# A change to a kernel

A Trainium2 kernel in raw Bass. Each change is traced through the code before it is run; then its result is given, and at the end why.

## The inputs

From the reference program:

~~~python
kernel_name = 'mk_adaln_d1_jaxref_r4_5d569c'
~~~

The reference program's inputs, by name, type and shape:

~~~text
L0_attn_x: float32 [4, 2048, 256]
L0_attn_head_dim_mask: int32 [128]
L0_attn_w_q: float32 [256, 128]
L0_attn_w_k: float32 [256, 128]
L0_attn_w_v: float32 [256, 128]
L0_attn_w_o: float32 [128, 256]
L0_ffn_shared_gate: float32 [512, 256]
L0_ffn_shared_up: float32 [512, 256]
L0_ffn_shared_down: float32 [256, 512]
L0_ffn_gate_w: float32 [8, 256, 512]
L0_ffn_up_w: float32 [8, 256, 512]
L0_ffn_down_w: float32 [8, 512, 256]
L0_ffn_router_w: float32 [8, 256]
L0_ffn_routing_bias: float32 [8]
L0_c: float32 [4, 256]
L0_wmod: float32 [256, 1536]
~~~

## The kernel

This version passes the check below. Parts that the changes do not touch are left out, as marked.

~~~python
from contextlib import ExitStack
from itertools import chain
import numpy as np
import concourse.bass as bass
from concourse import mybir
F32 = mybir.dt.float32
F32R = mybir.dt.float32r
BF16 = mybir.dt.bfloat16
I32 = mybir.dt.int32
U32 = mybir.dt.uint32
ALU = mybir.AluOpType
ACT = mybir.ActivationFunctionType
AX_X = mybir.AxisListType.X
P = 128
# ... lines 15 to 17 left out
def product(pe, out, l_hi, l_lo, r_hi, r_lo, first=True, last=True):
# ... lines 19 to 21 left out
def hold(eng, d, semaphore, value):
    eng.wait_ge(semaphore, value)
    eng.sem_inc(d.passed, 1)
def attention_phase(nc, d, x, cT_in, wmod, wqkv, wo, mask, router_w, router_bias):
    NB, S, H = x.shape
    D = P
    HC = H // P
    NT = S // P
    GQ = 256
    NG = S // GQ
    ALL = NB * NG
# ... lines 33 to 37 left out
    with ExitStack() as ctx:
        sb = lambda n, s, t: ctx.enter_context(nc.sbuf_tensor(n, s, t))
        sem = lambda n: ctx.enter_context(nc.semaphore(n))
# ... lines 41 to 43 left out
        y_bank = ctx.enter_context(nc.psum_tensor("y_bank", [P, 512], F32))
        rows, ident = d.mod_rows, d.ident
# ... lines 46 to 108 left out
        x_mm, vt_done, hT_hi_done, hT_lo_done = sem("x_mm"), sem("vt_done"), sem("hT_hi_done"), sem("hT_lo_done")
# ... lines 110 to 115 left out
        y_mm, x1_done = sem("y_mm"), sem("x1_done")
# ... lines 117 to 158 left out
        def _(sp):
            def chunk(m):
# ... lines 161 to 168 left out
            def store_piece(i):
                sp.wait_ge(piece_split, 2 * i + 2)
                o = W * (i % 3)
                for part, src in enumerate((piece_hi[:].bitcast(F32), piece_raw[:])):
                    sp.dma_start(d.w_parts[i // 3, :, part, o:o + W], src).then_inc(piece_out, 16)
# ... lines 174 to 183 left out
            sp.dma_start(d.bias[:], router_bias.to_broadcast([P, d.E])).then_inc(d.router_loaded, 16)
# ... lines 185 to 211 left out
        def _(pool):
            d.set_constants(pool)
            def reciprocal_deviation(m):
                pool.wait_ge(stats_done, 4 * m + 4)
                pool.tensor_scalar(veps[:, m % 3, :], mv[:, m % 3, :, 1], EPS, None, ALU.add).then_inc(rstd_done, 1)
# ... lines 217 to 219 left out
            def normalise(m):
                pool.wait_ge(rstd_done, 2 * m + 2)
                for t in range(2):
                    pool.tensor_scalar(XS[:, m % 3, t, :], XS[:, m % 3, t, :], mv[:, m % 3, t, 0:1],
                                       rstd[:, m % 3, t:t + 1], ALU.subtract, ALU.mult).then_inc(xhat_done, 1)
# ... lines 225 to 229 left out
            def bounded(gate, n):
                pool.tensor_scalar(sign[:], gate, 0.0, 2.0, ALU.is_ge, ALU.mult).then_inc(row_fix, 1)
# ... lines 232 to 234 left out
                pool.tensor_tensor(gate, gate, sign[:], ALU.mult).then_inc(row_fix, 1)
                pool.wait_ge(row_fix, n + 3)
                pool.tensor_scalar(gate, gate, FLOOR, None, ALU.max).then_inc(row_fix, 1)
                pool.wait_ge(row_fix, n + 4)
                pool.tensor_tensor(gate, gate, sign[:], ALU.mult).then_inc(row_fix, 1)
                pool.wait_ge(row_fix, n + 5)
            def output_weights(b):
                if b >= 2:
                    pool.wait_ge(y_mm, NG * (b - 1))
                pool.tensor_tensor(wo_gated[:], wo_masked[:], rows[:, b, 0:H], ALU.mult).then_inc(wo_split, 1)
# ... lines 245 to 258 left out
            pool.tensor_scalar(row_buf[:, 1, 0:H], row_buf[:, 1, 0:H], 1.0, None, ALU.add).then_inc(row_fix, 1)
# ... lines 260 to 289 left out
        def _(act):
            def turned(m):
# ... lines 292 to 294 left out
                for c in range(HC):
                    act.activation(vt[:, m % 2, GQ * c:GQ * c + GQ], x_home(m)[:, GQ * c:GQ * c + GQ], ACT.Identity,
                                   scale=mod_cols[:, 1, c, m // NG:m // NG + 1],
                                   bias=mod_cols[:, 0, c, m // NG:m // NG + 1]).then_inc(vt_done, 1)
            def rows_high(m):
                act.wait_ge(vt_done, 2 * m + 2)
# ... lines 301 to 382 left out
        def _(pe):
            def turn_rows(m):
                if m > NG:
                    pe.wait_ge(vq_lo_done, 2 * m)
                elif m >= 2:
                    pe.wait_ge(vt_done, 2 * m - 2)
# ... lines 389 to 452 left out
            def scores(G, c, h):
                b = G // NG
                if c == 0 and h == 0:
                    pe.wait_ge(k_lo_done, NG * (b + 1))
                    pe.wait_ge(vq_lo_done, 2 * G + 2)
                if G == 0 and c == 0 and h == 1:
                    pe.wait_ge(vq_lo_done, 2 * NG)
                for j in range(2):
                    o = PAIR * h + 512 * j
                    mm = product(pe, s_pair[h][:, 512 * j:512 * j + 512],
                                 qT_hi[:, G % QS, P * c:P * c + P], qT_lo[:, G % QS, P * c:P * c + P],
                                 kT_hi[b % 2][:, o:o + 512], kT_lo[b % 2][:, o:o + 512])
                    mm.then_inc(s_mm, 1)
# ... lines 466 to 490 left out
            def project(G):
# ... lines 492 to 494 left out
                if has_m(G + 1 + NG + 1):
                    pe.wait_ge(vt_done, 2 * (G + 1 + NG + 2))
# ... lines 497 to 501 left out
                mm.then_inc(y_mm, 1)
# ... lines 503 to 537 left out
        def _(dve):
# ... lines 539 to 545 left out
            def normalise(m):
                dve.wait_ge(rstd_done, 2 * m + 2)
                for t in range(2):
                    dve.tensor_scalar(XS[:, m % 3, t, :], XS[:, m % 3, t, :], mv[:, m % 3, t, 0:1],
                                      rstd[:, m % 3, t:t + 1], ALU.subtract, ALU.mult).then_inc(xhat_done, 1)
# ... lines 551 to 559 left out
            def values_queries_low(m):
# ... lines 561 to 565 left out
                dve.scalar_tensor_tensor(out=lo, in0=vq_home(m)[:, GQ:2 * GQ], scalar=SCALE, in1=hi.bitcast(F32),
                                         op0=ALU.mult, op1=ALU.subtract).then_inc(vq_lo_done, 1)
            statistics(0)
            dve.wait_ge(silu_c, 1)
            dve.tensor_scalar(ce[:], ce[:], 1.0, None, ALU.add).then_inc(silu_c, 1)
# ... lines 571 to 573 left out
            dve.tensor_tensor(cT[:], cT[:], ce[:], ALU.mult).then_inc(silu_c, 1)
# ... lines 575 to 579 left out
            dve.tensor_scalar(mod_cols[:, 1], cols[:, 1], 1.0, None, ALU.add).then_inc(mod_fix, 1)
# ... lines 581 to 591 left out
            dve.tensor_scalar(wo_masked[:], wo_raw, mask_f[:], None, ALU.mult).then_inc(w_split, 1)
# ... lines 593 to 619 left out
            def denominators(G):
                dve.wait_ge(exp_done, 4 * G + 4)
                dve.tensor_reduce(den[:, G % 2, :], esum[:, G % 2, :, :], AX_X, ALU.add).then_inc(den_done, 1)
# ... lines 623 to 627 left out
            def residual(G):
                dve.wait_ge(y_mm, G + 1)
                dve.wait_ge(den_done, 2 * G + 2)
                dve.wait_ge(xr_in[G % 3], 16 * (G // 3 + 1))
                for c in range(2):
                    tile = XR[:, G % 3, c, :]
                    dve.scalar_tensor_tensor(out=tile, in0=y_bank[:, H * c:H * c + H],
                                             scalar=rden[:, G % 2, c:c + 1], in1=tile,
                                             op0=ALU.mult, op1=ALU.add).then_inc(x1_done, 1)
# ... lines 637 to 689 left out
def inside(n, count):
    return not isinstance(n, int) or 0 <= n < count
def gated_blocks(ctx, nc, d, tag, count, H, I):
    HC, IC = H // P, I // P
# ... lines 694 to 696 left out
    sem = lambda n: ctx.enter_context(nc.semaphore(f"{tag}_{n}"))
    f.bank = [ctx.enter_context(nc.psum_tensor(f"{tag}_bank{i}", [P, 512], F32)) for i in range(8)]
    g_bank, u_bank, a_bank, x_bank = f.bank[0:4]
    f.y_bank = f.bank[4:6]
# ... lines 701 to 707 left out
    f.y_mm, f.y_out = sem("y_mm"), sem("y_out")
    of_rows = lambda columns: x_bank[:, 0:P * columns].rearrange("p (c t) -> p c t", t=P)
    def pair_rows(t, k):
        return t[:, k // 2 % 2, :, k % 2, :]
    def both_rows(t, k):
        first = k // 2 % 2
        return t[:, first:3:2 - first, :, k % 2, :]
    def block_rows(t, par):
# ... lines 716 to 724 stand in the diff
        mm.then_inc(f.xT_mm, 1)
    def pe_turn_products(pe, m, j, par):
        pe.wait_ge(f.prod_done, m + 1)
        if inside(m - 1, count):
# ... lines 729 to 739 left out
    def pe_pair_gate_up(pe, m, k, weights, up_free, value, beside=iter(())):
# ... lines 741 to 744 left out
        for out, hi, lo, done in ((g_bank, *weights[0], f.gate_mm), (up_home(k), *weights[1], f.up_mm)):
            if done is f.up_mm and value > 0:
                pe.wait_ge(up_free, value)
            for i in range(HALF_IC):
                o = P * (HALF_IC * (k % 2) + i)
                for c in range(HC):
                    x_hi, x_lo = flat(xT_hi, c), flat(xT_lo, c)
                    w_hi, w_lo = hi(c)[:, o:o + P], lo(c)[:, o:o + P]
                    for n, (w, x) in enumerate(((w_hi, x_hi), (w_hi, x_lo), (w_lo, x_hi))):
# ... lines 754 to 757 left out
                        small = next(beside, None)
                        if small:
                            small()
    def pe_down(pe, m, par, weights, free, value):
        pe.wait_ge(f.aT_lo_done, m + 1)
        pe.wait_ge(free, value)
# ... lines 764 to 767 left out
        mm.then_inc(f.y_mm, 1)
    def pe_pair_down(pe, m, k, third, weights, parts=(0, 1)):
# ... lines 770 to 777 left out
        if parts[-1] == 1:
            mm.then_inc(f.y_mm, 1)
# ... lines 780 to 807 left out
    def dve_pair_products_low(dve, m, at):
        dve.wait_ge(f.aT_hi_done, m + 1)
        dve.tensor_tensor(aT_lo[:, at, :], prod[:], aT_hi[:, at, :].bitcast(F32),
                          ALU.subtract).then_inc(f.aT_lo_done, 1)
    def dve_products(dve, m, up):
# ... lines 813 to 816 left out
        dve.tensor_tensor(prod[:], silu_g[:], up[:, 0:I], ALU.mult).then_inc(f.prod_done, 1)
    f.pair_rows, f.up_home, f.u_bank = pair_rows, up_home, u_bank
    f.pe_turn_rows, f.pe_turn_products, f.pe_gate_up, f.pe_down = pe_turn_rows, pe_turn_products, pe_gate_up, pe_down
# ... lines 820 to 823 left out
    f.dve_products_low, f.dve_pair_products_low = dve_products_low, dve_pair_products_low
    return f
def join_statistics(dve, d, b):
# ... lines 827 to 831 left out
    dve.tensor_tensor(both, mean(0), mean(1), ALU.add).then_inc(d.moments, 1)
    dve.tensor_tensor(squares, second(0), second(1), ALU.add).then_inc(d.moments, 1)
    dve.wait_ge(d.moments, 5 * b + 3)
    dve.scalar_tensor_tensor(out=gap, in0=gap, scalar=(d.row - 4) / 4.0, in1=gap,
                             op0=ALU.mult, op1=ALU.mult).then_inc(d.moments, 1)
    dve.wait_ge(d.moments, 5 * b + 4)
    dve.tensor_tensor(squares, squares, gap, ALU.add).then_inc(d.moments, 1)
def deviations(pool, d, b):
    tb = slice(d.TB * b, d.TB * b + d.TB)
    pool.wait_ge(d.moments, 5 * b + 5)
    pool.tensor_scalar(d.mean_gap[:, tb], d.squares[:, tb], 1.0 / (d.row - 4), EPS, ALU.mult, ALU.add
# ... lines 843 to 845 left out
def offsets(dve, d, first, last):
    tb = slice(d.TB * first, d.TB * last + d.TB)
    dve.wait_ge(d.rstd_done, 2 * last + 2)
    dve.scalar_tensor_tensor(out=d.offset[:, tb], in0=d.mean_sum[:, tb], scalar=-0.5, in1=d.rstd[:, tb],
                             op0=ALU.mult, op1=ALU.mult).then_inc(d.offset_done, 1)
def keep_busy(pe, d, out, n):
    for _ in range(n):
        pe.matmul(out[:, 0:4 * P].rearrange("p (k n) -> p k n", k=4), d.before[:],
                  d.ones[:].unsqueeze(1).to_broadcast([P, 4, P]), start=True, stop=True)
def columns_of(parts, lo_at, o, n):
    return lambda c: parts[:, o + n * c:o + n * c + n], lambda c: parts[:, lo_at + o + n * c:lo_at + o + n * c + n]
def ffn_phase(nc, d, out):
    E, I, W, ROW = d.E, d.I, d.piece, d.row
    H = ROW - 4
    HC, IC = H // P, I // P
    NB, NT, TB = d.NB, d.NT, d.TB
    T = P * NT
    STEPS = d.steps
    ALL = STEPS + d.extra
    B = d.blocks
    NBLK = B - 1
    L0 = ALL + NBLK
    LATE = NT - ALL
    GROUPS = len(d.groups)
    GS = STEPS // GROUPS
# ... lines 871 to 877 stand in the diff
    with ExitStack() as ctx:
        sb = lambda n, s, t: ctx.enter_context(nc.sbuf_tensor(n, s, t))
        sem = lambda n: ctx.enter_context(nc.semaphore(n))
        f = gated_blocks(ctx, nc, d, "f", L0 + LATE, H, I)
# ... lines 882 to 885 left out
        SLOT = 2 * GS * ROW
        in_slot = lambda ap: ap.rearrange("p (s t h) -> p s t h", s=2, t=GS)
        of_two = lambda ap: ap.rearrange("p (a n) -> p a n", a=2)
        more = sb("more_rows", [P, 2 * SLOT], F32)
        h_rows = [in_slot(part[:, SLOT * i:SLOT * i + SLOT]) for part in (spare, more) for i in range(2)]
# ... lines 891 to 897 left out
        assert o + 6 * H <= 2 * SLOT
        rstd, offset = d.rstd, d.offset
        ride = sb("ride", [P, 2, 4], F32)
        is_first = sb("is_first", [P, 2], F32)
        score = sb("score", [P, 2], F32)
        goes_to = sb("goes_to", [P, 2, 1], I32)
        slots = d.w_all[:, 0, 0:SLOTS * C * H].bitcast(F32).rearrange("p (r t h) -> p r t h", r=SLOTS, t=C)
        three = lambda n, t=F32: sb(n, [P, GS, 2, E], t)
# ... lines 906 to 909 left out
        best1, code1, best2, code2, total, gap, place2 = (
            sb(n, [P, GS, 2], F32) for n in ("best1", "code1", "best2", "code2", "total", "gap", "place2"))
        base = sb("base", [P, GROUPS + 1, E], F32)
        place_i = sb("place_i", [P, 2, NT], I32)
        count = sb("count", [P, E], F32)
# ... lines 915 to 919 left out
        PLAN_GROUP = GROUPS - 3
# ... lines 921 to 930 left out
        single_done, vt_done = sem("single_done"), sem("f_vt_done")
        gy_done, biased_done = sem("gy_done"), sem("biased_done")
        logit_mm, logit_done, prob_done = sem("logit_mm"), sem("logit_done"), sem("prob_done")
        route, rank_mm, placed = sem("route"), sem("rank_mm"), sem("placed")
        sent = [sem(f"sent{i}") for i in range(RING)]
        free_known, padded, plan = sem("free_known"), sem("padded"), sem("plan")
        h_in = [sem("h_in0"), sem("h_in1")]
# ... lines 938 to 944 stand in the diff
        SCORED = CHOSEN + 6
        ROUTE = SCORED + 6
        PLAN = 20 + E - 1
# ... lines 948 to 954 stand in the diff
        def steps(eng, step):
            for j in range(4):
                step(j, j % 2)
            with eng.Fori(2, NBLK // 2 - 1) as i:
# ... lines 959 to 962 left out
        def both_halves(m, o):
            b = m // TB
            return rows[:, b:b + NB // 2 + 1:NB // 2, o:o + H]
        def rows_at(m):
            return h_rows[m // GS % RING][:, :, m % GS, 0:H]
        def local(m):
            return m if m < ALL else m - L0
        def third(m):
            return m % 3 if m < ALL else (m - L0 + 2) % 3
        def step_of(s):
            return STEPS + s if s < d.extra else L0 + s - d.extra
        def single_norm(s):
            return early_norm[:, s % 2, :] if s < d.extra else late_norm[:, s % 2, :]
        def single_vt(s):
            return early_vt[:, s % 2, :] if s < d.extra else late_vt[:, s % 2, :]
        def shared_count(m):
            return m + 1 if m < ALL else ALL + m - L0 + 1
# ... lines 980 to 982 left out
        def _(sp):
            sp.dma_start(rows[:, :, 0:H], d.mod_d.rearrange("o (b n) -> o b n", b=NB)[:, :, 3 * H:4 * H]
                         .to_broadcast([P, NB, H])).then_inc(gate_loaded, 16)
# ... lines 986 to 989 left out
            for semaphore, value in d.x1_stored:
                sp.wait_ge(semaphore, value)
            for b in range(NB):
                if b not in d.first_half:
                    d.load_rows(sp, b)
            sp.wait_ge(d.s_const, d.n_tables)
            sp.dma_start(d.x_rows[d.spare_row:d.spare_row + P * E, :].rearrange("(e p) h -> p e h", p=P),
# ... lines 997 to 1002 stand in the diff
                sp.dma_start(d.x_rows[ds(row, P), :], d.pad[:]).then_inc(padded, 16)
            for b in range(NB):
                sp.wait_ge(x_loaded[b], 16)
            sp.wait_ge(gate_loaded, 80)
            sp.wait_ge(plan, PLAN)
            sp.wait_ge(f.xT_mm, ALL)
            sp.wait_ge(gy_done, ALL)
            for i in range(2):
                sp.wait_ge(sent[i], ONCE * (GROUPS // RING))
            sp.wait_ge(d.w_ready, 16)
            for e in range(1, E):
                if e >= 2:
                    end = sp.value_load(d.ends_i[0:1, e - 2:e - 1], min_val=0, max_val=NBLK)
                    hold(sp, d, f.y_mm, end + ALL)
                for k in range(PIECES):
                    part, o = k % 2, PIECE * (k // 2)
                    sp.dma_start(d.w_all[:, e % 2, 3 * W * part + o:3 * W * part + o + PIECE].bitcast(F32),
# ... lines 1020 to 1041 stand in the diff
            deviations(pool, d, NB - 1)
            for g, (first, size) in enumerate(d.groups):
                pool.wait_ge(rows_ready, first + size)
                pool.wait_ge(placed, 2 * g + 2)
                for i in range(size):
                    for part in range(2):
                        n = STEPS * part + first + i
                        for k in range(2):
                            pool.indirect_dma_start(
                                d.x_rows, bass.IndirectOffsetOnAxis(ap=place_i[:, k, n:n + 1], axis=0),
                                h_rows[g % RING][:, part, i, :], None).then_inc(sent[g % RING], 16)
            pool.wait_ge(padded, 16 * (E + 1))
            pool.wait_ge(plan, PLAN)
            for i in range(RING):
                pool.wait_ge(sent[i], ONCE * (GROUPS // RING))
            def load(j, par):
                row = pool.value_load(d.table[0:1, 0, at(j)], min_val=0, max_val=d.all_rows - P)
                pool.dma_start(h[:, par, :], d.x_rows[ds(row, P), :]).then_inc(h_in[par], 16)
            def scatter(j, par):
                if inside(j - 1, NBLK):
# ... lines 1062 to 1068 stand in the diff
                    hold(pool, d, f.xT_mm, j + ALL + 1)
                    load(j + 2, par)
                if inside(j - 2, NBLK):
# ... lines 1072 to 1084 stand in the diff
                if m % TB == 0:
                    act.wait_ge(offset_done, m // TB + 1)
                    for k in (m // TB, m // TB + NB // 2):
                        act.wait_ge(x_loaded[k], 16)
                g = m // GS
                if m % GS == 0 and g >= RING:
                    act.wait_ge(sent[g % RING], ONCE * (g // RING))
                for part in range(2):
                    n = m + STEPS * part
                    act.activation(rows_at(m)[:, part, :], Z[:, d.home(n), :], ACT.Identity, scale=rstd[:, n:n + 1],
                                   bias=offset[:, n:n + 1]).then_inc(norm_done, 1)
            def normalise_single(s):
                if s >= 2:
                    act.wait_ge(f.xT_mm, step_of(s - 2) + 1)
                n = STEPS + s
                act.activation(single_norm(s), Z[:, d.home(n), :], ACT.Identity, scale=rstd[:, n:n + 1],
                               bias=offset[:, n:n + 1]).then_inc(single_done, 1)
            def single_high(s):
                m = step_of(s)
                b = (STEPS + s) // TB
# ... lines 1105 to 1109 left out
                for c in range(HC):
                    act.activation(single_vt(s)[:, P * c:P * c + P], x_bank[:, P * c:P * c + P], ACT.Identity,
                                   scale=d.mod_cols[:, 1, c, b:b + 1], bias=d.mod_cols[:, 0, c, b:b + 1]
                                   ).then_inc(vt_done, 1)
                act.wait_ge(vt_done, HC * s + HC)
# ... lines 1115 to 1121 left out
            for n in range(ALL):
                if n + 3 < STEPS:
                    normalise(n + 3)
                elif n + 3 < ALL:
# ... lines 1126 to 1136 left out
                if n < STEPS and n % GS == GS - 2:
                    act.wait_ge(logit_done, n // GS + 1)
                    act.activation(probs[:], logits[:], ACT.Sigmoid).then_inc(prob_done, 1)
            def output(j, par):
                act.wait_ge(f.y_mm, j + ALL + 1)
                act.wait_ge(told, 3 * j + 3)
# ... lines 1143 to 1161 left out
            for i in range(LATE):
# ... lines 1163 to 1170 left out
                else:
                    f.act_pair_products_high(act, m - 1, third(m - 1))
                if i + 2 < LATE:
                    single_high(s + 2)
                f.act_silu(act, m)
            f.act_pair_products_high(act, L0 + LATE - 1, third(L0 + LATE - 1))
        @block.tensor
        def _(pe):
            def router(n):
                def small(part, c, low):
                    x = (f.xT_lo if low else f.xT_hi)[:, 2 if part else n // 2 % 2, c, n % 2, :]
                    o = 4 * E * (n % GS) + 2 * E * part
# ... lines 1183 to 1186 left out
                    if part == 1 and c == HC - 1:
                        mm.then_inc(logit_mm, 1)
                order = [(0, False)] + [(c, True) for c in range(HC)] + [(c, False) for c in range(1, HC)]
                return iter([lambda part=part, c=c, low=low: small(part, c, low)
                             for part in range(2) for c, low in order])
# ... lines 1192 to 1203 left out
                mm.then_inc(rank_mm, 1)
            def turn(m):
                if m < STEPS:
                    ap = rows_at(m)
                    f.pe_turn_rows(pe, m, 2 * HC, lambda c: ap[:, c // HC, P * (c % HC):P * (c % HC) + P],
# ... lines 1209 to 1215 stand in the diff
            def down_block(j, par, weights):
                if inside(j - 2, NBLK):
                    f.pe_down(pe, j + ALL, par, weights, y_copied, j - 1)
                else:
                    f.pe_down(pe, j + ALL, par, weights, f.y_out, j + ALL - 1)
            def bank_free(m):
                if m >= L0 and m - 2 < L0:
                    pe.wait_ge(y_copied, m - ALL - 1)
                elif m >= 2:
                    pe.wait_ge(f.y_out, shared_count(m - 2))
# ... lines 1226 to 1230 left out
            def third_of(m):
                base = m - local(m)
                return lambda k: third(base + k)
# ... lines 1234 to 1239 left out
            for n in range(ALL):
                if n + 2 < ALL:
                    turn(n + 2)
                elif n + 1 == ALL:
                    turn_block(0, 0)
                if n % 2 and n >= 3:
                    down_pair(n - 3)
                if n + 1 < STEPS:
                    pe.wait_ge(f.xT_lo_done, n + 2)
                    if n and (n + 1) % GS == 0:
# ... lines 1250 to 1256 stand in the diff
                def columns(o, n):
                    return lambda c: d.w_all[:, ds(e & 1, 1), o + n * c:o + n * c + n]
                return [(columns(W * k, n), columns(3 * W + W * k, n)) for k, n in enumerate((I, I, H))]
            def experts(i):
# ... lines 1261 to 1263 left out
            def step(j, par):
# ... lines 1265 to 1267 left out
                if inside(j - 2, NBLK):
                    down_block(j - 2, par, weights_of(who[par]))
                elif inside(j - 1, NBLK):
                    down_pair(ALL - 2)
                if inside(j - 1, NBLK):
# ... lines 1273 to 1276 left out
                if inside(j + 1, NBLK):
# ... lines 1278 to 1280 left out
                if isinstance(j, int) and j >= NBLK - 2:
                    turn(L0 + j - (NBLK - 2))
            steps(pe, step)
            for i in range(LATE):
                m = L0 + i
# ... lines 1286 to 1289 left out
                if i + 2 < LATE:
# ... lines 1291 to 1293 left out
                if i == 1:
                    f.pe_pair_gate_up(pe, m, i, shared_weights, f.aT_lo_done, L0)
                else:
                    f.pe_pair_gate_up(pe, m, i, shared_weights, f.prod_done, m - 1 if i else m)
            last = L0 + LATE - 2
            for k in range(2):
                pe.wait_ge(f.aT_lo_done, last + k + 1)
# ... lines 1301 to 1305 left out
        def _(dve):
            def scale(m):
                dve.wait_ge(norm_done, 2 * m + 2)
                dve.tensor_tensor(rows_at(m), rows_at(m), both_halves(m, 2 * H),
                                  ALU.mult).then_inc(scaled_done, 1)
            def shift(m):
                dve.wait_ge(scaled_done, m + 1)
                dve.tensor_tensor(rows_at(m), rows_at(m), both_halves(m, H),
                                  ALU.add).then_inc(rows_ready, 1)
# ... lines 1315 to 1319 left out
            def add_logits(g):
                if g == 0:
                    dve.wait_ge(d.router_loaded, 32)
                dve.wait_ge(logit_mm, GS * (g + 1))
                parts = l_bank[:, 0:4 * E * GS].rearrange("p (q k e) -> p q k e", k=2, e=E)
                by_tile = lambda v: v[:, :, :, :].rearrange("p t s e -> p (t s) e")
                dve.tensor_tensor(by_tile(biased), parts[:, :, 0, :], bias[:].unsqueeze(1).to_broadcast([P, 2 * GS, E]),
                                  ALU.add).then_inc(biased_done, 1)
                dve.wait_ge(biased_done, g + 1)
                dve.tensor_tensor(by_tile(logits), parts[:, :, 1, :], by_tile(biased), ALU.add).then_inc(logit_done, 1)
            def gated(m):
                dve.wait_ge(f.y_mm, m + 1)
                if m == 0:
                    dve.wait_ge(gate_loaded, 80)
                dve.tensor_tensor(gys[m >= L0][:, m % 2, :], f.y_bank[m % 2][:, 0:H], rows[:, tile_of(m) // TB, 0:H],
                                  ALU.mult).then_inc(f.y_out, 1)
            def shared_out(m):
                dve.wait_ge(f.y_out, shared_count(m))
                z = Z[:, d.home(tile_of(m)), :]
                dve.tensor_tensor(z, gys[m >= L0][:, m % 2, :], z, ALU.add).then_inc(gy_done, 1)
# ... lines 1340 to 1352 left out
            def choose_first(g):
                if g == 0:
                    dve.wait_ge(d.s_const, d.n_tables)
                dve.wait_ge(prob_done, g + 1)
                routed(dve.tensor_reduce(two_d(best1), three_d(probs), AX_X, ALU.max))
                routed(dve.tensor_tensor(three_d(same), three_d(probs), wide(best1), ALU.is_equal))
                routed(dve.tensor_tensor(three_d(coded), three_d(same), codes, ALU.mult))
                routed(dve.tensor_reduce(two_d(code1), three_d(coded), AX_X, ALU.max))
                routed(dve.tensor_tensor(three_d(pick1), three_d(coded), wide(code1), ALU.is_equal))
                routed(dve.scalar_tensor_tensor(out=three_d(rest), in0=three_d(pick1), scalar=-4.0,
                                                in1=three_d(probs), op0=ALU.mult, op1=ALU.add))
            def choose_second(g):
                routed(dve.tensor_reduce(two_d(best2), three_d(rest), AX_X, ALU.max))
                routed(dve.tensor_tensor(three_d(same), three_d(rest), wide(best2), ALU.is_equal))
                routed(dve.tensor_tensor(three_d(coded), three_d(same), codes, ALU.mult))
                routed(dve.tensor_reduce(two_d(code2), three_d(coded), AX_X, ALU.max))
                routed(dve.tensor_tensor(three_d(pick2), three_d(coded), wide(code2), ALU.is_equal))
                routed(dve.tensor_tensor(three_d(chosen_bf), three_d(pick1), three_d(pick2), ALU.add))
                assert r[0] == ROUTE * g + CHOSEN
            def scores(g):
                first, size = d.groups[g]
                routed(dve.tensor_tensor(two_d(total), two_d(best1), two_d(best2), ALU.add))
                routed(dve.reciprocal(two_d(total), two_d(total)))
                routed(dve.tensor_tensor(two_d(gap), two_d(best1), two_d(best2), ALU.subtract))
                routed(dve.tensor_copy(riding(g, 0), in_group(d.tokens[:], first, size)))
                routed(dve.tensor_tensor(riding(g, 2), best2[:], total[:], ALU.mult))
                routed(dve.tensor_tensor(riding(g, 3), gap[:], total[:], ALU.mult))
                assert r[0] == ROUTE * g + SCORED
            def place(g):
                first, size = d.groups[g]
                dve.wait_ge(rank_mm, g + 1)
                cols = 2 * size * E
                routed(dve.tensor_tensor(three_d(slot), r_bank[:, 0:cols].rearrange("p (t e) -> p t e", e=E),
                                         base[:, g, :].unsqueeze(1).to_broadcast([P, 2 * size, E]), ALU.add))
                routed(dve.tensor_tensor(base[:, g + 1, :], r_bank[:, cols:cols + E], base[:, g, :], ALU.add))
                for k, (pick, to) in enumerate(((pick1, riding(g, 1)), (pick2, place2[:]))):
                    routed(dve.tensor_tensor(three_d(coded), three_d(slot), three_d(pick), ALU.mult))
                    routed(dve.tensor_reduce(to, coded[:], AX_X, ALU.add))
                    dve.tensor_copy(in_group(place_i[:, k, :], first, size), to).then_inc(placed, 1)
# ... lines 1392 to 1406 stand in the diff
                ins.then_inc(plan, 1)
                p[0] += 1
                dve.wait_ge(plan, p[0])
            def plan_ends():
                dve.wait_ge(sent[PLAN_GROUP % RING], ONCE * (PLAN_GROUP // RING + 1))
                op(dve.tensor_tensor(count[:], base[:, GROUPS, :], d.first_row[:, 0:E], ALU.subtract))
                op(dve.tensor_tensor(over, count[:].unsqueeze(2).to_broadcast([P, E, d.most]),
                                     c.limits[:].unsqueeze(1).to_broadcast([P, E, d.most]), ALU.is_gt))
                op(dve.tensor_reduce(nblocks[:], over, AX_X, ALU.add))
                op(dve.tensor_copy(ends[:], nblocks[:]))
                for e in range(1, E):
                    op(dve.tensor_tensor(ends[:, e:e + 1], ends[:, e - 1:e], nblocks[:, e:e + 1], ALU.add))
            def plan_experts():
                op(dve.memset(starts[:, 0:1], 0.0))
                op(dve.tensor_copy(starts[:, 1:E + 1], ends[:]))
                op(dve.scalar_tensor_tensor(out=moved[:], in0=starts[:], scalar=-float(P), in1=d.first_row[:, 0:E + 1],
                                            op0=ALU.mult, op1=ALU.add))
                op(dve.tensor_tensor(jump[:], moved[:, 1:E + 1], moved[:, 0:E], ALU.subtract))
                op(dve.tensor_tensor(behind, c.numbers[:].unsqueeze(2).to_broadcast([P, B, E]),
                                     ends[:].unsqueeze(1).to_broadcast([P, B, E]), ALU.is_ge))
                op(dve.memset(expert_of[:, 0:2], 0.0))
                op(dve.tensor_reduce(expert_of[:, 2:], behind[0:1, :, 0:E - 1], AX_X, ALU.add))
# ... lines 1429 to 1432 left out
                for k in (2, 1, 0):
                    op(dve.scalar_tensor_tensor(out=packed[:, k], in0=so_far, scalar=float(E), in1=digit[k],
                                                op0=ALU.mult, op1=ALU.add))
                    so_far = packed[:, k]
                op(dve.tensor_copy(d.table[:, 1, 0:B // 2], packed[:, 0]))
            def plan_rows():
                op(dve.tensor_tensor(behind, behind, jump[:].unsqueeze(1).to_broadcast([P, B, E]), ALU.mult))
                op(dve.tensor_reduce(moved_by[:], behind, AX_X, ALU.add))
                op(dve.tensor_tensor(d.block_rows[:], c.own_rows[:], moved_by[:], ALU.add))
                op(dve.tensor_copy(d.table[:, 0], d.block_rows[0:1]))
                op(dve.tensor_copy(d.ends_i[:], ends[0:1]))
                assert p[0] == PLAN, p[0]
            def rides(j, par):
                if inside(j - 2, NBLK):
                    dve.wait_ge(told, 3 * j - 3)
                dve.wait_ge(h_in[par], 16 * half(j, par) + 16)
                dve.tensor_copy(ride[:, par, :], h[:, par, H:H + 4]).then_inc(ride_done, 1)
            def tell(j, par):
                dve.wait_ge(ride_done, j + 1)
                if inside(j - 2, NBLK):
                    hold(dve, d, y_sent[par], 16 * half(j, par))
# ... lines 1454 to 1473 stand in the diff
            scale(1)
            shift(1)
            f.dve_both_low(dve, 0, 0)
            scale(2)
# ... lines 1478 to 1480 left out
            for n in range(ALL):
                if n == 2:
                    offsets(dve, d, NB - 1, NB - 1)
                if n + 3 < STEPS:
                    scale(n + 3)
                if n >= 3:
                    gated(n - 3)
                if n + 3 < STEPS:
                    shift(n + 3)
                if n >= 3:
                    shared_out(n - 3)
                if n >= 1:
                    f.dve_pair_products_low(dve, n - 1, third(n - 1))
                if n + 2 < STEPS:
                    f.dve_both_low(dve, n + 2, n + 2)
                elif n + 2 < ALL:
                    single_low(n + 2 - STEPS)
                elif n + 1 == ALL:
# ... lines 1499 to 1514 stand in the diff
                    gated(j + ALL - 3)
                if inside(j - 1, NBLK):
                    f.dve_products_low(dve, j + (ALL - 1), 1 - par)
                else:
                    f.dve_pair_products_low(dve, ALL - 1, third(ALL - 1))
                if inside(j + 1, NBLK):
                    f.dve_rows_low(dve, j + (ALL + 1), 1 - par)
                if not inside(j - 3, NBLK):
                    shared_out(j + ALL - 3)
                f.dve_products(dve, j + ALL, f.u_bank)
                if inside(j - 1, NBLK):
                    tell(j - 1, 1 - par)
                if inside(j + 1, NBLK):
                    rides(j + 1, 1 - par)
                if isinstance(j, int) and j >= NBLK - 2:
# ... lines 1530 to 1565 stand in the diff
    d.minus_half = sb("minus_half", [P, 16], F32)
    d.before = sb("before", [P, P], BF16)
    d.ones = sb("ones", [P, P], BF16)
    d.codes = sb("codes", [P, E], F32)
    d.first_row = sb("first_row", [P, E + 1], F32)
# ... lines 1571 to 1575 left out
    sets += [(d.codes[:, e:e + 1], float(E - e)) for e in range(E)]
    sets += [(d.first_row[:, e:e + 1], float(d.capacity * e)) for e in range(E + 1)]
# ... lines 1578 to 1589 left out
        pool.wait_ge(d.s_const, d.n_const)
    def set_tables(pool):
        H = d.row - 4
        count = lambda out, step, n, base, by_row: pool.iota(
            out, pattern=[[step, n]], base=base, channel_multiplier=by_row,
# ... lines 1595 to 1603 stand in the diff
    d.set_constants = set_constants
    d.set_tables = set_tables
def layer(nc, x, mask, cT_in, wmod, wqkv, wo, shared_gate, shared_up, shared_down, router_w, router_bias,
          gate_w, up_w, down_w, out):
    d = Namespace()
    NB, S, H = x.shape
    E = router_w.shape[2]
    T = NB * S
    TOP = 2
    d.NB, d.NT, d.E = NB, T // P, E
    d.capacity = T + P
    d.spare_row = E * d.capacity
    d.all_rows = d.spare_row + E * P
    d.most = T // P
    d.blocks = TOP * T // P + E
    I = shared_gate.shape[2]
    d.piece = H * I // P
    d.row = H + 4
# ... lines 1622 to 1635 stand in the diff
    d.matrices += [one_row(a[e]) for e in range(E) for a in (gate_w, up_w, down_w)]
    with ExitStack() as ctx:
        sb = lambda n, s, t: ctx.enter_context(nc.sbuf_tensor(n, s, t))
        sem = lambda n: ctx.enter_context(nc.semaphore(n))
        d.mod_rows = sb("mod_rows", [P, NB, 3 * H], F32)
        d.stats1 = sb("stats1", [P, T // P, 6], F32)
        d.mean_gap, d.mean_sum, d.squares, d.rstd, d.offset = (
            sb(n, [P, T // P], F32) for n in ("mean_gap", "mean_sum", "squares", "rstd1", "offset1"))
# ... lines 1644 to 1656 left out
        sb("z_region", [P, T // P, H], F32)
        d.z_at = nc.sbuf_base - 4 * T // P * H
        sb("w_region", [P, 6 * d.piece], F32)
        d.w_shared_at = nc.sbuf_base - 24 * d.piece
        d.Z = nc.alloc_sbuf_tensor_at("Z", [P, T // P, H], F32, offset=d.z_at)
# ... lines 1662 to 1664 left out
        d.home = lambda n: d.TB * batches.index(n // d.TB) + n % d.TB
        def load_rows(sp, b):
            t = d.home(d.TB * b)
            sp.dma_start(d.Z[:, t:t + d.TB, :], d.x1[S * b:S * b + S, :].rearrange("(t p) h -> p t h", p=P)
# ... lines 1669 to 1675 left out
        d.tokens = sb("tokens", [P, d.NT], F32)
        d.pad = sb("pad", [P, d.row], F32)
# ... lines 1678 to 1687 left out
    H = a["wmod"].shape[0]
# ... lines 1689 to 1716 left out
~~~

## The check

Each version is built for the chip and then run in the instruction-level simulator with its race detector on. The run must end, and the outputs must be finite and agree with the reference within bounds. A version can fail by a data race, a semaphore race, a deadlock, NaN or inf, wrong values, a read of memory that it has not written, or a refusal by the build. The simulator fills memory that was never written with NaN and refuses most reads of bytes that still belong to an earlier tile. The race detector takes semaphore waits and drains, with what follows from them, as order. Queue order serves between TensorE's matmuls and transposes, except in the row-tile case below; on another engine it does not order a compute instruction's write after an earlier compute instruction's read, whatever the distance. It also counts as data races, when nothing orders them, two engines on one PSUM bank and 32-partition quadrant, reads included; two matmuls from different row tiles of one tiling mode into one bank and quadrant; and two Pool instructions in which different Q7 cores both read or both write the same 16 partitions, the cores being counted from each operand's start partition. A wait on an engine's compute instruction covers its earlier compute instructions. Most reads of SBUF or PSUM bytes last written under another tensor's name are refused, padding included.

## Change 1, to the kernel above

~~~diff
--- before.py
+++ after.py
@@ -716,9 +716,11 @@
         return t[:, 2, :, par, :]
     def up_home(k):
         return (u_bank, a_bank)[k % 2]
-    def pe_turn_rows(pe, m, columns, rows, ready, value):
+    def pe_turn_rows(pe, m, columns, rows, ready, value, free=None, taken=0):
         pe.wait_ge(ready, value)
-        if inside(m - 1, count):
+        if free is not None:
+            pe.wait_ge(free, taken)
+        elif inside(m - 1, count):
             pe.wait_ge(f.xT_lo_done, m)
         for c in range(columns):
             mm = pe.transpose(x_bank[:, P * c:P * c + P], rows(c), d.ident[:])
@@ -871,7 +873,22 @@
     RING = d.ring
     C = 2
     CHUNKS = NT // C
+    ZEROS = 16
     SLOTS = 8
+    chunk_order, chunks_of = [], []
+    resting = iter(range(ALL // C))
+    for i in range(LATE):
+        chunks_of.append([])
+        goal = (CHUNKS - 2) * max(0, i - 2) // (LATE - 3)
+        if i >= 4 and i % 2 == 0:
+            chunks_of[i].append((ALL + i - 4) // C)
+        while len(chunk_order) + len(chunks_of[i]) < goal:
+            chunks_of[i].append(next(resting))
+        first = len(chunk_order)
+        chunk_order += chunks_of[i]
+        chunks_of[i] = list(range(first, len(chunk_order)))
+    chunk_order += [CHUNKS - 1, CHUNKS - 2]
+    assert sorted(chunk_order) == list(range(CHUNKS))
     PIECE = I
     PIECES = 6 * W // PIECE
     Z, rows = d.Z, d.mod_rows
@@ -938,7 +955,7 @@
         y_sent = [sem("y_sent0"), sem("y_sent1")]
         y_copied, ride_done, told = sem("y_copied"), sem("ride_done"), sem("told")
         y_in = [sem(f"y_in{i}") for i in range(SLOTS)]
-        y_sum = [sem(f"y_sum{i}") for i in range(SLOTS)]
+        zeroed = sem("zeroed")
         gated_done, out_done, stored = sem("gated"), sem("out_done"), sem("stored")
         block = ctx.enter_context(nc.Block())
         CHOSEN = 12
@@ -948,7 +965,7 @@
         ONCE = 16 * 2 * 2 * GS
         LOG_E = E.bit_length() - 1
         shared_weights = [columns_of(d.w_shared, 3 * W, W * k, n) for k, n in enumerate((I, I, H))]
-        y_v = d.y_rows[0:2 * T, :].rearrange("(k t p) h -> k p t h", k=2, p=P)
+        y_v = d.y_rows[0:T, :].rearrange("(t p) h -> p t h", p=P)
         half = lambda j, par: j // 2 if isinstance(j, int) else (j - par) // 2
         def at(j):
             return slice(j, j + 1) if isinstance(j, int) else ds(j, 1)
@@ -997,6 +1014,11 @@
                          d.pad[:].unsqueeze(1).to_broadcast([P, E, ROW])).then_inc(padded, 16)
             sp.dma_start(d.w_all[:, 0, :].bitcast(F32), d.w_parts[1].rearrange("p a n -> p (a n)")
                          ).then_inc(d.w_ready, 16)
+            for k in range(ZEROS):
+                sp.dma_start(y_v[:, NT // ZEROS * k:NT // ZEROS * (k + 1), :],
+                             d.pad[:, 0:H].unsqueeze(1).to_broadcast([P, NT // ZEROS, H])).then_inc(zeroed, 16)
+                sp.wait_ge(zeroed, 16 * k + 16)
+            sp.dma_start(d.y_rows[T:T + P, :], d.pad[:, 0:H]).then_inc(zeroed, 16)
             sp.wait_ge(free_known, 1)
             for e in range(E):
                 row = sp.value_load(free_i[0:1, e:e + 1], min_val=0, max_val=d.all_rows - P)
@@ -1020,22 +1042,27 @@
                                  d.w_parts[e + 1, :, part, o:o + PIECE]).then_inc(d.w_ready, 16)
                     sp.wait_ge(d.w_ready, 16 * (PIECES * (e - 1) + k + 2))
             def load(k):
-                sp.dma_start(slots[:, k % SLOTS], y_v[0, :, C * k:C * k + C, :]).then_inc(y_in[k % SLOTS], 16)
+                n = C * chunk_order[k]
+                sp.dma_start(slots[:, k % SLOTS], y_v[:, n:n + C, :]).then_inc(y_in[k % SLOTS], 16)
             sp.wait_ge(f.y_mm, L0)
             for par in range(2):
                 sp.wait_ge(y_sent[par], 16 * ((NBLK + 1 - par) // 2))
             for k in range(SLOTS):
                 load(k)
             for k in range(CHUNKS):
+                if k == CHUNKS - 2:
+                    continue
                 sp.wait_ge(out_done, k + 1)
-                if k == CHUNKS - 1:
-                    sp.wait_ge(gy_done, NT)
-                n = C * k
+                n = C * chunk_order[k]
                 sp.dma_start(out[n // TB, :, n % TB:n % TB + C, :], Z[:, d.home(n):d.home(n) + C, :]
                              ).then_inc(stored, 16)
                 if k + SLOTS < CHUNKS:
                     load(k + SLOTS)
-            sp.wait_ge(stored, 16 * CHUNKS)
+            n = C * chunk_order[CHUNKS - 2]
+            for t in range(C):
+                sp.wait_ge(gy_done, ALL + t + 1)
+                sp.dma_start(out[n // TB, :, n % TB + t, :], Z[:, d.home(n + t), :]).then_inc(stored, 16)
+            sp.wait_ge(stored, 16 * (CHUNKS - 1 + C))
         @block.gpsimd
         def _(pool):
             d.set_tables(pool)
@@ -1062,7 +1089,7 @@
                     hold(pool, d, y_sent[1 - par], 16 * half(j - 1, 1 - par) + 16)
                 hold(pool, d, y_copied, j + 1)
                 pool.indirect_dma_start(d.y_rows, bass.IndirectOffsetOnAxis(ap=goes_to[:, par, :], axis=0),
-                                        y[:, par, :], None).then_inc(y_sent[par], 16)
+                                        y[:, par, :], None, compute_op=ALU.add).then_inc(y_sent[par], 16)
             def step(j, par):
                 if inside(j + 2, NBLK):
                     pool.wait_ge(ride_done, j + 1)
@@ -1072,13 +1099,10 @@
                     scatter(j - 2, par)
             load(0, 0)
             load(1, 1)
+            pool.wait_ge(zeroed, 16 * ZEROS + 16)
             steps(pool, step)
             scatter(NBLK - 2, NBLK % 2)
             scatter(NBLK - 1, (NBLK - 1) % 2)
-            for k in range(CHUNKS):
-                pool.wait_ge(y_in[k % SLOTS], 16 * (k // SLOTS + 1))
-                pool.dma_start(slots[:, k % SLOTS], y_v[1, :, C * k:C * k + C, :], accum_op=ALU.add
-                               ).then_inc(y_sum[k % SLOTS], 16)
         @block.scalar
         def _(act):
             def normalise(m):
@@ -1209,7 +1233,9 @@
                                    rows_ready, m + 1)
                 else:
                     s = tile_of(m) - STEPS
-                    f.pe_turn_rows(pe, m, HC, lambda c: single_norm(s)[:, P * c:P * c + P], single_done, s + 1)
+                    after_single = s not in (0, d.extra)
+                    f.pe_turn_rows(pe, m, HC, lambda c: single_norm(s)[:, P * c:P * c + P], single_done, s + 1,
+                                   vt_done if after_single else None, HC * s)
             def turn_block(j, par):
                 f.pe_turn_rows(pe, j + ALL, HC, lambda c: h[:, par, P * c:P * c + P], h_in[par],
                                16 * half(j, par) + 16)
@@ -1250,7 +1276,7 @@
                         pe.wait_ge(logit_done, (n + 1) // GS)
                 smalls = chain(router(0), router(1)) if n == 0 else router(n + 1) if n + 1 < STEPS else iter(())
                 f.pe_pair_gate_up(pe, n, n, shared_weights, f.prod_done, n - 1, smalls)
-                if n % GS == 0 and 1 <= n // GS <= GROUPS:
+                if n % GS == 1 and 1 <= n // GS <= GROUPS:
                     ranks(n // GS - 1)
             pe.wait_ge(plan, PLAN)
             def weights_of(e):
@@ -1392,15 +1418,8 @@
                 assert r[0] == ROUTE * (g + 1)
             def routing(n):
                 g, i = (n - GS + 1) // GS, (n - GS + 1) % GS
-                if 0 <= g < GROUPS - 1:
+                if 0 <= g < GROUPS:
                     (choose_first, choose_second, scores, place)[i](g)
-                elif g == GROUPS - 1 and i == 0:
-                    choose_first(g)
-                elif g == GROUPS - 1 and i == 1:
-                    choose_second(g)
-                    scores(g)
-                elif g == GROUPS - 1 and i == 2:
-                    place(g)
             p = [0]
             c = d.consts
             def op(ins):
@@ -1454,20 +1473,30 @@
                 dve.tensor_tensor(is_first[:, par:par + 1], ride[:, par, 1:2], d.block_rows[:, at(j)],
                                   ALU.is_equal).then_inc(told, 1)
                 dve.wait_ge(told, 3 * j + 1)
-                dve.scalar_tensor_tensor(out=goes_to[:, par, :], in0=is_first[:, par:par + 1], scalar=-float(T),
-                                         in1=ride[:, par, 0:1], op0=ALU.mult, op1=ALU.add).then_inc(told, 1)
+                dve.tensor_copy(goes_to[:, par, :], ride[:, par, 0:1]).then_inc(told, 1)
                 dve.scalar_tensor_tensor(out=score[:, par:par + 1], in0=is_first[:, par:par + 1],
                                          scalar=ride[:, par, 3:4], in1=ride[:, par, 2:3],
                                          op0=ALU.mult, op1=ALU.add).then_inc(told, 1)
             def gate_chunk(k):
-                dve.wait_ge(y_sum[k % SLOTS], 16 * (k // SLOTS + 1))
-                gate = rows[:, C * k // TB, 0:H].unsqueeze(1).to_broadcast([P, C, H])
+                dve.wait_ge(y_in[k % SLOTS], 16 * (k // SLOTS + 1))
+                c = chunk_order[k]
+                if ALL <= C * c < NT - C:
+                    dve.wait_ge(f.y_out, shared_count(L0 + C * c + C - 1 - ALL))
+                gate = rows[:, C * c // TB, 0:H].unsqueeze(1).to_broadcast([P, C, H])
                 dve.tensor_tensor(slots[:, k % SLOTS], slots[:, k % SLOTS], gate, ALU.mult).then_inc(gated_done, 1)
             def output_chunk(k):
-                own = Z[:, d.home(C * k):d.home(C * k) + C, :]
-                dve.wait_ge(gy_done, max(ALL, C * k + C if k < CHUNKS - 1 else C * k))
+                n = C * chunk_order[k]
+                own = Z[:, d.home(n):d.home(n) + C, :]
+                dve.wait_ge(gy_done, ALL)
                 dve.wait_ge(gated_done, k + 1)
                 dve.tensor_tensor(own, own, slots[:, k % SLOTS], ALU.add).then_inc(out_done, 1)
+            def add_late(i):
+                k = chunk_order.index((ALL + i) // C)
+                m = L0 + i
+                dve.wait_ge(f.y_mm, m + 1)
+                dve.wait_ge(y_in[k % SLOTS], 16 * (k // SLOTS + 1))
+                part = slots[:, k % SLOTS, (ALL + i) % C, :]
+                dve.tensor_tensor(part, f.y_bank[m % 2][:, 0:H], part, ALU.add).then_inc(f.y_out, 1)
             dve.tensor_copy(base[:, 0, :], d.first_row[:, 0:E]).then_inc(d.base_set, 1)
             scale(0)
             shift(0)
@@ -1499,16 +1528,16 @@
                     rides(0, 0)
                     f.dve_rows_low(dve, ALL, 0)
                 routing(n)
-                if n == STEPS + 1:
+                if n == STEPS + 2:
                     dve.tensor_copy(free_i[:], base[0:1, GROUPS, :]).then_inc(free_known, 1)
                 f.dve_products(dve, n, f.up_home(n))
                 if n < STEPS and n % GS == GS - 2:
                     add_logits(n // GS)
-                if n == STEPS + 2:
+                if n == STEPS + 3:
                     plan_ends()
-                if n == STEPS + 3:
+                if n == STEPS + 4:
                     plan_experts()
-                if n == STEPS + 4:
+                if n == STEPS + 5:
                     plan_rows()
             def step(j, par):
                 if not inside(j - 3, NBLK):
@@ -1530,36 +1559,30 @@
                     single_low(d.extra + j - (NBLK - 2))
             steps(dve, step)
             tell(NBLK - 1, (NBLK - 1) % 2)
-            chunk = 0
             for i in range(LATE):
                 m = L0 + i
                 if i >= 3:
-                    gated(m - 3)
+                    add_late(i - 3)
                 if i == 0:
                     f.dve_products_low(dve, m - 1, (NBLK - 1) % 2)
                 else:
                     f.dve_pair_products_low(dve, m - 1, third(m - 1))
                 if i + 2 < LATE:
                     single_low(d.extra + i + 2)
-                if i >= 3:
-                    shared_out(m - 3)
                 f.dve_products(dve, m, f.up_home(i))
-                while 2 * (chunk + 1) <= 3 * (i - 2) and C * chunk + C - ALL <= i - 2:
-                    gate_chunk(chunk)
-                    output_chunk(chunk)
-                    chunk += 1
+                for k in chunks_of[i]:
+                    gate_chunk(k)
+                    output_chunk(k)
             last = L0 + LATE - 1
-            gated(last - 2)
-            shared_out(last - 2)
-            f.dve_pair_products_low(dve, last, third(last))
-            assert chunk == CHUNKS - 2, chunk
             gate_chunk(CHUNKS - 2)
             output_chunk(CHUNKS - 2)
+            f.dve_pair_products_low(dve, last, third(last))
+            add_late(LATE - 3)
             gate_chunk(CHUNKS - 1)
             output_chunk(CHUNKS - 1)
             for m in (last - 1, last):
                 gated(m)
-                dve.wait_ge(out_done, CHUNKS)
+                dve.wait_ge(out_done, CHUNKS - 1)
                 shared_out(m)
 def constants(nc, d, sb, sem, E, NBLK):
     d.ident = sb("ident", [P, P], F32)
@@ -1595,9 +1618,9 @@
             allow_small_or_imprecise_dtypes=True).then_inc(d.s_const, 1)
         count(c.numbers[:], 1, NBLK, 0, 0)
         count(c.own_rows[:], P, NBLK, 0, 1)
-        count(d.tokens[:], P, d.NT, P * d.NT, 1)
+        count(d.tokens[:], P, d.NT, 0, 1)
         pool.memset(d.pad[:, 0:H], 0.0).then_inc(d.s_const, 1)
-        count(d.pad[:, H:H + 1], 1, 1, 2 * P * d.NT, 1)
+        count(d.pad[:, H:H + 1], 1, 1, P * d.NT, 1)
         pool.memset(d.pad[:, H + 1:H + 2], -1.0).then_inc(d.s_const, 1)
         pool.memset(d.pad[:, H + 2:H + 4], 0.0).then_inc(d.s_const, 1)
         pool.wait_ge(d.s_const, d.n_tables)
@@ -1622,14 +1645,14 @@
     d.TB = S // P
     d.early = NB // 2
     d.steps = T // P // 2
-    d.extra = 8
+    d.extra = 10
     d.ring = 4
     chunk = 4
     d.groups = [(n, chunk) for n in range(0, d.steps, chunk)]
     d.x1 = nc.dram_tensor("x1", (T, H), F32, kind="Internal").ap()
     d.x_rows = nc.dram_tensor("x_rows", (d.all_rows, d.row), F32, kind="Internal").ap()
     d.mod_d = nc.dram_tensor("mod_d", (1, NB * 4 * H), F32, kind="Internal").ap()
-    d.y_rows = nc.dram_tensor("y_rows", (TOP * T + P, H), F32, kind="Internal").ap()
+    d.y_rows = nc.dram_tensor("y_rows", (T + P, H), F32, kind="Internal").ap()
     d.w_parts = nc.dram_tensor("w_parts", (E + 1, P, 2, 3 * d.piece), F32, kind="Internal").ap()
     one_row = lambda a: a.rearrange("p a b -> p (a b)")
     d.matrices = [one_row(a) for a in (shared_gate, shared_up, shared_down)]
~~~

### Trace

1. Hunks, in order.
- `pe_turn_rows` gains `free, taken` in place of the `xT_lo_done` wait; it guards `x_bank`.
- `chunk_order` and `chunks_of` are built; `ZEROS = 16`.
- `y_sum` becomes `zeroed`; `y_v` covers T rows.
- SP zeroes `y_rows` with 17 DMAs. Loads and stores follow `chunk_order`, and the last stored chunk is split by tile.
- The pool scatter gets `compute_op=ALU.add`; the second-half accumulate loop goes.
- Single turns wait on `vt_done`. `ranks` moves to `n % GS == 1`.
- The last group's routing follows the common pattern; `free_i` and the plan move one step later.
- `goes_to` becomes a copy. `gate_chunk` and `output_chunk` are reindexed, and `add_late` adds `y_bank` into `slots`.
- The DVE late loop is rewritten. `tokens` base is 0, `pad` base is T, `extra` is 10, `y_rows` is T+P rows.

2. Sizes. The score rows use 512*2 keys in each of two halves, so S=2048 and TB=16. The old assertion `chunk == CHUNKS - 2`, with `2*(chunk+1) <= 3*(i-2)` and LATE=CHUNKS-8, needs CHUNKS of at least 29. NB=4 fits: NT=64, STEPS=32, GROUPS=8, CHUNKS=32. Then ALL=42 and LATE=22.

3. Does the order builder end with every chunk once? goal = 30*(i-2)//19.
- i=3: 1, [0]. i=4: 3, [21,1]. i=5: 4, [2]. i=6: 6, [22,3]. i=7: 7, [4]. i=8: 9, [23,5]. i=9: 11, [6,7]. i=10: 12, [24].
- i=16: 22, [27,14]. i=20: 28, [29,18]. i=21: 30, [19,20].
- Late chunks 21..29 are nine and resting chunks 0..20 are twenty-one, 30 together. Then 31 and 30 follow. The assertion holds and `next(resting)` never runs dry.

4. Can `add_late` wait for a slot that is never loaded? Positions of 21..29 are 1, 4, 7, 11, 14, 17, 20, 23, 26; chunk 30 is at 31. Position k is loaded after `out_done` k-7. `add_late(0)` at i=3 needs position 1, among the first eight. `add_late(6)` at i=9 needs position 11, so `out_done` 4; 9 outputs exist by i=8. `add_late(16)` at i=19 needs 19 and has 25. `add_late(18)` at i=21 needs 24 and has 28. No cycle there.

5. The first load needs every `y_sent`, hence the last block's `output`. DVE has passed `tell(NBLK-1)` and iterations 0 to 2 before `add_late(0)`. The PE side of the last block's down product needs nothing from DVE i=3. The exact ACT line for that output is left out. However, `bank_free(L0+1)` already needs `y_copied` = NBLK before the late pair goes down, and nothing printed makes `y_copied` depend on DVE i=3.

6. `y_out` counts: 42 early, then one per `add_late` 0..19, giving 62; `gated` for the last two gives 63 and 64. `gate_chunk` of chunk 21 waits `shared_count(L0+1)` = 44, which is add_late(0) and (1), run at i=3 and the start of i=4. Chunk 30 waits 62, just after `add_late(LATE - 3)`. This wait also orders the same-engine read after write. `shared_out(last-1)` waits 63, after its `gated`. PE's `bank_free(L0+2)` waits 43, which is `add_late(0)`, so a bank is never rewritten early. `add_late` has one PSUM input and an SBUF output: legal on the Vector engine.

7. Do tiles 62 and 63 get both parts? Position 30 is chunk 31, outside `C * c < NT - C`, so its routed part goes into Z first. `wait_ge(out_done, CHUNKS - 1)` = 31 covers that write, then `shared_out` adds the shared part. SP skips k=30, stores chunk 30 at `out_done` 32, then tiles 62 and 63 at `gy_done` 43 and 44. Stores are 31+2=33, equal to `CHUNKS - 1 + C`. All other late tiles get gate*(routed+shared)+Z, the same formula. `output_chunk` waiting only for `gy_done` ALL suffices, as early tiles are finished there.

8. Slot reuse: `load(k + SLOTS)` follows `out_done` k+1, after gate and output of that slot. `y_in` can then only have advanced for a consumed chunk, so its waits are exact.

9. Accumulating scatter. The Trainium skill's DMA page warns that an accumulate beside another access of the same bytes loses data, and that repeated indices inside one DMA lose additions. Between DMAs: scatter j holds `y_sent[1 - par]` at `16 * half(j - 1, 1 - par) + 16`, the previous scatter, so a chain orders all. For dynamic j, `inside` is true. Inside one DMA: a block belongs to one expert, its tokens are distinct, and pad rows carry T+p, distinct by partition. T+p stays below T+P. It is issued from the pool queue, as accumulation requires.

10. Zeroing: the source `d.pad[:, 0:H]` is set by pool, and SP has waited `s_const` for `n_tables`. Sixteen DMAs of four tiles cover T rows and the seventeenth the pad rows. Pool waits `16 * ZEROS + 16` = 272, the full count, before the first scatter. SP's intermediate waits each follow one DMA, so no value is ambiguous. The loads wait for all `y_sent`.

11. `goes_to`: tokens are now 0..T-1, so both choices add into one row. `is_first` still selects the score. `told` still rises three times per block.

12. `x_bank` under the new wait. For s not 0 or 10, the previous turn is single s-1. Its `x_bank` reads are the printed activations into `single_vt`, HC increments each, so `vt_done >= HC*s` covers them. s=10 follows a block turn and keeps `xT_lo_done`; so does s=0. The body of `single_low` is left out; the rounding after `wait_ge(vt_done, HC * s + HC)` indicates that `single_vt` is the source.

13. The dropped wait also ordered DVE's low(s-2) before ACT rewrites `single_vt` slot s%2. Is that lost? ACT's `act_pair_products_high(n-2)` works on `prod` and so needs DVE's products of n-2, which come after DVE's low of n in the same iteration. With m=n+2 that is low(m-2). An earlier ACT iteration therefore supplies the order. The late loop prints the same sequence, products before `single_high`.

14. Routing. `add_logits(g)` at n=4g+2, first choice 4g+3, second 4g+4, scores 4g+5, place 4g+6. `ranks(g)` is on PE at 4g+5, after `chosen_bf`, before place. The last ranks come at 33, place at 34, `free_i` at 34, plan at 35 to 37, all below 42. `chosen_bf` is rewritten at 4g+8, after place waited `rank_mm`. PE's gate and up of 4g+5 waits only `prod_done` 4g+4, so no circle closes.

15. `extra` from 8 to 10: parity of ALL is kept, so `y_bank[m % 2]` is stable. `third(40)`=1 and `third(41)`=2. Block 1 reuses slot 1 in step 2, after `down_pair(ALL - 2)` in step 1; block 0 uses slot 0 of tile 39, taken down at n=41. Both are in PE order ahead of the block's product turn.

16. No fault is found. The riskiest access is the accumulating scatter into `y_rows`, closed by the `y_sent[1 - par]` hold and `zeroed` at 272. Next is the weaker `x_bank` wait, closed by `vt_done` at HC*s. Residual doubt lies in left-out lines. The forecast is a pass.

Verdict before the run: it passes the check (chance of passing: 83 in 100).

### Result

The version passed the check. It also gave the right result on a Trainium2 chip.

## Why change 1 passed

A near version deadlocked:

~~~text
DeadlockException: Deadlock detected!
simulate(): machine quiescent with 6 timeline(s) still parked — deadlock:
  Core 0: DVE waits for an instruction of its own.
  The program has branches, so an instruction said to be still to come may never run.
  Core 0: DVE is stuck at I-17628 (TensorTensor, kernel.py:1490): gated (Sem214) is 31 and must be >= 32. DVE I-17631 (TensorTensor, kernel.py:1484) would add 1, but comes 2 instructions after this wait, on the same engine.
[cut]
~~~

From that version to this one:

~~~diff
--- before.py
+++ after.py
@@ -888,5 +888,5 @@
         chunk_order += chunks_of[i]
         chunks_of[i] = list(range(first, len(chunk_order)))
-    chunk_order += [CHUNKS - 2, CHUNKS - 1]
+    chunk_order += [CHUNKS - 1, CHUNKS - 2]
     assert sorted(chunk_order) == list(range(CHUNKS))
     PIECE = I
@@ -1050,5 +1050,7 @@
             for k in range(SLOTS):
                 load(k)
-            for k in range(CHUNKS - 1):
+            for k in range(CHUNKS):
+                if k == CHUNKS - 2:
+                    continue
                 sp.wait_ge(out_done, k + 1)
                 n = C * chunk_order[k]
@@ -1057,5 +1059,5 @@
                 if k + SLOTS < CHUNKS:
                     load(k + SLOTS)
-            n = C * chunk_order[CHUNKS - 1]
+            n = C * chunk_order[CHUNKS - 2]
             for t in range(C):
                 sp.wait_ge(gy_done, ALL + t + 1)
@@ -1479,5 +1481,5 @@
                 dve.wait_ge(y_in[k % SLOTS], 16 * (k // SLOTS + 1))
                 c = chunk_order[k]
-                if C * c >= ALL and k < CHUNKS - 1:
+                if ALL <= C * c < NT - C:
                     dve.wait_ge(f.y_out, shared_count(L0 + C * c + C - 1 - ALL))
                 gate = rows[:, C * c // TB, 0:H].unsqueeze(1).to_broadcast([P, C, H])
@@ -1573,12 +1575,13 @@
                     output_chunk(k)
             last = L0 + LATE - 1
+            gate_chunk(CHUNKS - 2)
+            output_chunk(CHUNKS - 2)
             f.dve_pair_products_low(dve, last, third(last))
             add_late(LATE - 3)
-            for k in (CHUNKS - 1, CHUNKS - 2):
-                gate_chunk(k)
-                output_chunk(k)
+            gate_chunk(CHUNKS - 1)
+            output_chunk(CHUNKS - 1)
             for m in (last - 1, last):
                 gated(m)
-                dve.wait_ge(out_done, CHUNKS)
+                dve.wait_ge(out_done, CHUNKS - 1)
                 shared_out(m)
 def constants(nc, d, sb, sem, E, NBLK):
~~~

`output_chunk` waits by position: `dve.wait_ge(gated_done, k + 1)`, while each `gate_chunk` adds one to `gated_done`. This holds only if DVE takes positions in ascending order. The rule comes from the code and the message.

The builder places 30 positions (0 to 29). The tail then runs position 30, and after `add_late(LATE - 3)` position 31, so their waits are for 31 and 32. DVE wants chunk 31 first, because chunk 30 needs that last `add_late`. `chunk_order += [CHUNKS - 1, CHUNKS - 2]` puts chunk 31 at position 30, so data order and count order agree.

The near version kept chunk 31 at position 31 and ran `for k in (CHUNKS - 1, CHUNKS - 2)`. Its `gate_chunk(31)` brought the count to 31, and `output_chunk(31)` asked for 32. The message says exactly that: `gated (Sem214) is 31 and must be >= 32`. The missing increment, I-17631, comes two instructions later on DVE; it is likely the gate multiply of position 30.

Moving chunk 31 also requires the gate test `ALL <= C * c < NT - C` and the SP skip of position 30 with its split store. The DVE wait `out_done` at `CHUNKS - 1` is enough for chunk 31, but by the code `CHUNKS` would also be met, since `output_chunk(CHUNKS - 1)` comes before it. Versions lacking only one of these were not run.

The trace in hindsight. No single step decided it: steps 3, 4, 6 and 7 together place and count the tail correctly. The real risk was missed. No step follows `gated_done`, and step 16 names the scatter as riskiest.

Step 14 has a false phrase, "waits only `prod_done` 4g+4": the same PE trip first runs `pe.wait_ge(f.xT_lo_done, n + 2)`, which is 4g+7. DVE supplies that in its trip 4g+4, so nothing breaks.

Step 2's shapes are inferred from partly printed code. Steps 5, 12, 13 and 14 lean on left-out lines (ACT `output`, `single_low`, the early ACT order, the start of `pe_pair_gate_up`). The simulator pass settles their deadlock and race doubts for the simulator; for the chip, only the right result was seen.

To carry over. When a change reorders work whose waits use the position as a cumulative count, list the positions in the order the engine executes them, tail included, and check that each wait `k + 1` follows at least k + 1 increments, with the one it needs among the first k + 1.
